# A change to a kernel

A Trainium2 kernel in raw Bass. Each change is traced through the code before it is run; then its result is given, and at the end why.

## The inputs

From the reference program:

~~~python
kernel_name = 'mk_prb_d1_jaxref_r8_8be2cf'
~~~

The reference program's inputs, by name, type and shape:

~~~text
L0_attn_x: float32 [16, 256, 128]
L0_attn_W_kv: float32 [128, 32]
L0_attn_g_kv: float32 [32]
L0_attn_W_kdec: float32 [32, 128]
L0_attn_W_vdec: float32 [32, 128]
L0_attn_W_q: float32 [128, 64]
L0_attn_W_qdec: float32 [64, 128]
L0_attn_W_krope: float32 [128, 512]
L0_attn_W_qrope: float32 [64, 512]
L0_attn_W_o: float32 [128, 128]
L0_ffn_Wg: float32 [128, 8]
L0_ffn_W1: float32 [8, 128, 512]
L0_ffn_b1: float32 [8, 512]
L0_ffn_W2: float32 [8, 512, 128]
L0_ffn_b2: float32 [8, 128]
L0_ffn_Ws1: float32 [128, 512]
L0_ffn_bs1: float32 [512]
L0_ffn_Ws2: float32 [512, 128]
L0_ffn_bs2: float32 [128]
~~~

## The kernel

This version passes the check below. Parts that the changes do not touch are left out, as marked.

~~~python
import math
from contextlib import ExitStack
import concourse.bass as bass
from concourse import mybir
F32 = mybir.dt.float32
F32R = mybir.dt.float32r
BF16 = mybir.dt.bfloat16
I32 = mybir.dt.int32
U32 = mybir.dt.uint32
ALU = mybir.AluOpType
ACT = mybir.ActivationFunctionType
AX = mybir.AxisListType
P = 128
B, T, C = 16, 256, 128
NT = T // P
TILES = B * NT
H, DC, DR = 16, 8, 32
D = DC + DR
HD = H * DC
RKV, RQ = 32, 64
E, F = 8, 512
FC = F // P
NE = E + 1
SCALE = float(D) ** -0.5
NEG = -1.0e30
KQ = 3 * D
KK = KQ + 2
V_SLOTS = 3
# ... lines 29 to 35 stand in the diff
STEPS = 4
PH = 2 * HG
ROW = PH * D
MAX_AT, NEG_AT, SC_AT = 14, 18, 22
TURN_AT = {3: (1, 0), 0: (2, 1), 1: (2, 2), 2: (2, 3)}
FIRST, LAST = -7, NG + 7
HL_SLOTS, X_SLOTS, P_SLOTS = 3, 3, 2 * HG
HL_SLOT = NT * PH * KQ
def known(b):
    return 0 <= b < B
def group(g):
    return 0 <= g < NG
def heads_of(g):
    first = 8 * (g % PER // 2) + g % 2
    return slice(first, min(first + 8, H), 2)
def head_of(g, n):
    return 8 * (g % PER // 2) + 2 * n + g % 2
def staged(t, s, at):
    g, n = divmod(STEPS * t + s - at, HG)
    return (g, n) if group(g) else (None, n)
def begun(t, s, at):
    g, n = staged(t, s, at)
    return g if n == 0 else None
def out_batch(t):
    return (t - 10) // PER if t % PER == 2 and known((t - 10) // PER) else None
def added_batch(t):
    return (t - 11) // PER if t % PER == 3 and known((t - 11) // PER) else None
# ... lines 63 to 71 stand in the diff
    if s == 2 and group(t - 6) and (t - 6) % 2 == 1:
        return t - 6
    return None
def units_at(t, s):
    units = []
    g, n = staged(t, s, MAX_AT)
# ... lines 78 to 82 left out
    g = begun(t, s, NEG_AT)
    if g is not None:
        units.append((g, ("n",)))
    if s == 1 and out_batch(t) is not None:
        units.append((out_batch(t), ("o",)))
    if s == 3 and out_batch(t) is not None:
        units.append((out_batch(t), ("w",)))
    return units
B_BANKS = 3
UNIT_NO = {}
for _t in range(FIRST, LAST + 1):
    for _s in range(STEPS):
        for _unit in units_at(_t, _s):
            UNIT_NO[_unit] = len(UNIT_NO)
UNITS = len(UNIT_NO)
def bank_of(k):
    return k % B_BANKS
# ... lines 100 to 110 left out
GT = 8
GROUPS = TILES // GT
SEGS = GROUPS * E
READY = [2 * GT * P * (q + 1) // SLOTS + E - 1 for q in range(GROUPS)]
ADD_AT = {17: ((0, 0),), 18: ((0, 1),), 19: ((1, 0),), 20: ((1, 1),), 21: ((2, 0),), 22: ((2, 1),), 23: ((3, 0),),
          24: ((3, 1),), 25: ((4, 0), (4, 1)), 26: ((5, 0),), 27: ((5, 1),), 28: ((6, 0),), 29: ((6, 1),),
# ... lines 117 to 131 stand in the diff
def at_least(eng, sem, value):
    if value <= 0:
        return
    eng.wait_ge(sem, value)
class Chain:
    def __init__(self, eng, sem, b, per_batch):
        self.eng, self.sem, self.b, self.per, self.n = eng, sem, b, per_batch, 0
    def add(self, ins):
        self.n += 1
        ins.then_inc(self.sem, 1)
        return self.n
    def need(self, n=None):
        self.eng.wait_ge(self.sem, self.b * self.per + (self.n if n is None else n))
def build(nc, x, W_kv, g_kv, W_kdec, W_vdec, W_q, W_qdec, W_krope, W_qrope, W_o,
# ... lines 146 to 148 left out
    parts_d = nc.dram_tensor("xn_parts", (P, 2, B * T), F32R).ap()
# ... lines 150 to 152 left out
    with ExitStack() as ctx:
        def sb(name, shape, dt):
            return ctx.enter_context(nc.sbuf_tensor(name, shape, dt))
        def sem(name):
            return ctx.enter_context(nc.semaphore(name))
# ... lines 158 to 166 left out
        wqa = sb("wqa", [2 * RQ, H, D], F32R)
        wqb = sb("wqb", [2 * RQ, H, D], F32R)
# ... lines 169 to 185 left out
        unit = sb("unit", [P, H], F32)
# ... lines 187 to 189 left out
        smt = sb("smt", [P, NT, SMW], F32)
        sq = sb("sq", [P, NT, RKV], F32)
        ss = sb("ss", [P, NT], F32)
        rs = sb("rs", [P, NT], F32)
        qs = sb("qs", [P, NT, 2, RQ], F32R)
        ks = sb("ks", [P, NT, 3, RKV], F32R)
        qsT = sb("qsT", [2 * RQ, NT, P], F32R)
        ksT = [sb(f"ksT_{n}", [3 * RKV, NT, P], F32R) for n in range(2)]
# ... lines 198 to 201 left out
        oT = sb("oT", [P, T], F32)
# ... lines 203 to 223 left out
        before = sb("before", [P, P], BF16)
# ... lines 225 to 235 left out
        cmp_gt, cmp_eq = (tables[:, i * GT * E * E // 2:(i + 1) * GT * E * E // 2].bitcast(BF16)
# ... lines 237 to 258 left out
        PR = ctx.enter_context(nc.psum_tensor("projections", [P, 1024], F32))
        later = [ctx.enter_context(nc.psum_tensor(f"bank{i}", [P, 512], F32)) for i in range(2, 8)]
        banks = [PR[:, 0:512], PR[:, 512:1024]] + [bank[:, :] for bank in later]
        B_PS, ST_PS, PV_PS = (banks[2], banks[3], banks[7]), banks[4:6], banks[6]
# ... lines 263 to 272 left out
        def stacked(g, i):
            odd, j = divmod(i, NT)
            return QK[0:KQ, g // PER % 2, g % 2, heads_of(g // 2 * 2 + odd), j * P:(j + 1) * P]
# ... lines 276 to 298 left out
        s_rstd = sem("deviation_inverted")
        s_ms = sem("mean_square_ready")
        s_rs = sem("mean_square_inverted")
        s_xh = sem("xn_high_ready")
        s_xl = sem("xn_low_ready")
# ... lines 304 to 309 stand in the diff
        s_turned = sem("projections_rotated")
        s_v = sem("values_ready")
        s_rot = sem("rotation_added")
        s_hi = sem("heads_high_ready")
        s_lo = sem("heads_low_ready")
        s_bfill = sem("ring_bank_filled")
        s_bfree = [sem(f"ring_bank{i}_read") for i in range(B_BANKS)]
# ... lines 317 to 321 left out
        s_pv = sem("group_values_done")
# ... lines 323 to 333 left out
        s_pos = sem("places_counted")
# ... lines 335 to 340 left out
        s_sc = [sem(f"rows{q}_scattered") for q in range(GROUPS)]
# ... lines 342 to 386 left out
        def stacks_turned(b):
            return afills["k", b]
        def beats():
            return [(t, s) for t in range(FIRST, LAST + 1) for s in range(STEPS)]
        def ring_empty(eng):
            for i in range(B_BANKS):
                eng.wait_ge(s_bfree[i], (UNITS - 1 - i) // B_BANKS + 1)
        @block.sync
        def _(sp):
# ... lines 396 to 399 left out
            sp.dma_start(raw_sm[:, 0:RKV], W_kv).then_inc(s_wsm, 16)
            sp.dma_start(raw_sm[:, RKV:RKV + RQ], W_q).then_inc(s_wsm, 16)
            sp.dma_start(raw_sm[:, RKV + RQ:SMW], Wg).then_inc(s_wsm, 16)
            sp.dma_start(raw_kr, W_krope).then_inc(s_wkr, 16)
            for n in range(2):
                sp.dma_start(raw_qr[n * RQ:(n + 1) * RQ, :], W_qrope).then_inc(s_wq, 16)
                sp.dma_start(raw_qd[n * RQ:(n + 1) * RQ, :], W_qdec).then_inc(s_wq, 16)
# ... lines 407 to 412 left out
            for par in range(2):
                sp.dma_start(QK[KQ:KK, par, 1, :, :].rearrange("p h t -> p (h t)").bitcast(F32)
                             .rearrange("p (n c) -> p n c", c=512),
                             pflat[0:2, 0:512].unsqueeze(1).to_broadcast([2, 8, 512])).then_inc(s_ones, 16)
# ... lines 417 to 427 left out
            def place_maxima(g, part):
# ... lines 429 to 432 left out
                else:
                    sp.wait_ge(s_bfree[bank_of(k)], freed(k))
                sp.dma_start(QK[KQ + part:KQ + part + 1, g // PER % 2, 0, heads_of(g), :].bitcast(F32),
                             mT[part][:, g % 2, :].bitcast(F32)).then_inc(s_mrow[g % 2], 16)
# ... lines 437 to 441 left out
            def store_weights(e):
                sp.wait_ge(s_whi, 2 * (e + 1))
                sp.wait_ge(s_wlo, 2 * (e + 1))
                for part in range(2):
                    sp.dma_start(w_d[e, :, part, :].bitcast(F32), w_split[part][:, :].bitcast(F32)).then_inc(s_wst, 16)
                if e + 1 < NE:
                    load_raw(e + 1)
            def fill(row):
                sp.dma_start(rows_d[bass.ds(row, SLOTS), :].rearrange("(p i) c -> p i c", i=4),
                             zeros[:, :].unsqueeze(1).to_broadcast([P, 4, C])).then_inc(s_fill, 16)
# ... lines 452 to 456 left out
            def load_shared(n):
                if n == 0:
                    sp.wait_ge(s_bfill, UNIT_NO[NG - 1, ("t", 3)] + 1)
                    for i in range(X_SLOTS):
                        sp.wait_ge(s_xst[i], 16 * ((B - 1 - i) // X_SLOTS + 1))
# ... lines 462 to 495 left out
            sp.wait_ge(s_pfill, NG)
# ... lines 497 to 543 left out
        def _(pool):
# ... lines 545 to 553 left out
            memset(unit[:, :], 1.0).then_inc(s_mask, 1)
# ... lines 555 to 562 left out
            def preset_router():
# ... lines 564 to 569 left out
                nc.gpsimd.affine_select(out=tri8[:, :, :], in_=tri8[:, :, :], compare_op=ALU.is_gt, fill=0.0,
                                        base=0, pattern=[[1, E], [-1, E]], channel_multiplier=0).then_inc(s_late, 1)
                nc.gpsimd.affine_select(out=before[:, :], in_=before[:, :], compare_op=ALU.is_gt, fill=0.0,
# ... lines 573 to 577 left out
            def take_low(g):
                pool.wait_ge(s_hi, g + 1)
                nc.gpsimd.tensor_tensor(low_of(g), rotated(g), high_of(g)[:, :, 0:D], ALU.subtract).then_inc(s_lo, 1)
            def split_weights(e, part):
                raw, high = w_raw[:, part * F:(part + 1) * F], w_split[part][:, 0:F]
                if part == 0:
                    pool.wait_ge(s_wl, 32 * (e + 1))
                    at_least(pool, s_wst, 32 * e)
# ... lines 586 to 591 stand in the diff
                if s == 2 and group(t):
                    add_turned(t)
                b = batch_at(t, -6)
                if s == 0 and b is not None:
                    pool.wait_ge(s_var, b + 1)
                    nc.gpsimd.tensor_tensor(rstd[:, :], rstd[:, :], mhalf[:, :], ALU.pow).then_inc(s_rstd, 1)
# ... lines 598 to 600 left out
                    for j in range(NT):
                        i = b * NT + j
                        nc.gpsimd.tensor_scalar(xn[:, i, :], xres[:, i, :], mv[:, j, 0:1], rstd[:, j:j + 1],
                                                ALU.subtract, ALU.mult).then_inc(s_xn, 1)
                b = batch_at(t, -3)
# ... lines 606 to 611 stand in the diff
                    preset_router()
                for part in range(2):
                    if s == 3 and weights_at(t, 1 + 2 * part) is not None:
                        split_weights(weights_at(t, 1 + 2 * part), part)
                q, picks = scatters_at(t) if s == 0 else (None, ())
# ... lines 617 to 627 left out
            for q in range(GROUPS):
                for n in range(2):
                    pool.wait_ge(s_yst[n], 16 * ((READY[q] + 1 - n) // 2))
                for t in range(q * GT, (q + 1) * GT):
                    if q < GROUPS - 1:
# ... lines 633 to 642 left out
        def _(sc):
            act_f = nc.scalar.activation
            for dst, src in ((raw_kv[:, 0:HD], W_kdec), (raw_kv[:, HD:2 * HD], W_vdec),
                             (g_rep, g_kv.rearrange("(r a) -> r a", a=1))):
                for n in range(3):
                    sc.dma_start(dst[n * RKV:(n + 1) * RKV, :], src).then_inc(s_wkv, 16)
            sc.dma_start(table[:, :], rope).then_inc(s_rope, 16)
            sc.wait_ge(s_const, 4)
            act_f(identr[:, :], ident[:, :], ACT.Copy).then_inc(s_cast, 1)
            act_f(identb[:, :], ident[:, :], ACT.Copy).then_inc(s_cast, 1)
            sc.wait_ge(s_wsm, 16 * 3)
            act_f(wsm[:, 0:SMW], raw_sm, ACT.Copy).then_inc(s_whc, 1)
            def copy_query_weights():
                sc.wait_ge(s_wkr, 16)
                act_f(wkr[:, 0, :, :], raw_kr.rearrange("p (h d) -> p h d", h=H), ACT.Copy).then_inc(s_whc, 1)
                sc.wait_ge(s_wq, 16 * 4)
                act_f(wqa[:, :, 0:DC], raw_qd.rearrange("p (h d) -> p h d", h=H), ACT.Copy).then_inc(s_whc, 1)
                act_f(wqa[:, :, DC:D], raw_qr.rearrange("p (h d) -> p h d", h=H), ACT.Copy).then_inc(s_whc, 1)
            def read_biases():
                sc.wait_ge(s_biasT, 1)
                act_f(bias[:, 0:NE * FC + E], banks[2][:, 0:NE * FC + E], ACT.Copy).then_inc(s_bias, 1)
                act_f(bias[:, NE * FC + E:], banks[2][:, NE * FC + E:NE * FC + NE], ACT.Copy, scale=0.1)\
                    .then_inc(s_bias, 1)
            def exponential(g, n):
                sc.wait_ge(s_st, HG * g + n + 1)
                at_least(sc, s_pv, g - 1)
                act_f(prob[:, g % 2 * HG + n, :], ST_PS[n % 2][:, 0:3 * P], ACT.Exp, scale=SCALE).then_inc(s_exp, 1)
            def put_stack(g, i):
                k = UNIT_NO[g, ("t", i)]
                sc.wait_ge(s_bfill, k + 1)
                act_f(stacked(g, i), B_PS[bank_of(k)][0:KQ, :].rearrange("p (h t) -> p h t", h=HG), ACT.Copy)\
                    .then_inc(s_bfree[bank_of(k)], 1)
            def put_max(g):
                k = UNIT_NO[g, ("n",)]
                sc.wait_ge(s_bfill, k + 1)
                at_least(sc, s_mrow[g % 2], 32 * (g // 2))
                act_f(mT[0][:, g % 2, :], B_PS[bank_of(k)][0:HG, 0:T], ACT.Copy).then_inc(s_mhi, 1)
            def read_values(g):
                sc.wait_ge(s_turned, g + 1)
                at_least(sc, s_pv, g // PER * PER - PER * (V_SLOTS - 1))
                first = 8 * (g % PER // 2)
                for odd in range(2):
                    act_f(vaug[:, g // PER % V_SLOTS, :, first + odd:first + PH:2, 2 * DC * odd:2 * DC * odd + DC],
                          prs[:, :, ROW:ROW + PH * DC].rearrange("p j (n a d) -> p j n a d", a=2, d=DC)[:, :, :, odd, :],
                          ACT.Copy).then_inc(s_v, 1)
            def part_heads(g):
                sc.wait_ge(s_rot, g + 1)
                if g >= HL_SLOTS:
                    sc.wait_ge(s_bfill, UNIT_NO[g - HL_SLOTS, ("t", 3)] + 1)
                act_f(high_of(g).rearrange("p m (a d) -> p m a d", a=2),
                      rotated(g).unsqueeze(2).to_broadcast([P, NT * PH, 2, D]), ACT.Copy).then_inc(s_hi, 1)
            for t, s in beats():
                if (t, s) == (-6, 1):
# ... lines 696 to 707 stand in the diff
                    at_least(sc, s_xst[b % X_SLOTS], 16 * (b // X_SLOTS))
                    at_least(sc, s_pfill, PER * (b - X_SLOTS + 1))
                    act_f(xhl[b % X_SLOTS][:, 0, :], banks[0][:, 0:T], ACT.Copy).then_inc(s_xh, 1)
# ... lines 711 to 726 stand in the diff
                if group(t - lag):
                    put_stack(t - lag, i)
                if s == 2 and group(t) and t % 2:
                    read_values(t)
                if s == 3 and pair_at(t) is not None:
                    pair = pair_at(t)
# ... lines 733 to 742 stand in the diff
                if s == 0 and q is not None:
                    sc.wait_ge(s_rt, q + 1)
                    act_f(pr[:, :, :], pr[:, :, :], ACT.Exp).then_inc(s_exr, 1)
            def block_high(m):
                if not is_routed(m):
                    return
                sc.wait_ge(s_xt, PASSES[m][1] + 1)
                at_least(sc, s_l1, (m - 1) * FC)
                act_f(xT[m % 2][:, 0, :], banks[6][:, :], ACT.Copy).then_inc(s_xth, 1)
# ... lines 752 to 757 left out
            def activate(m):
                if m >= NP:
                    return
                if m == 2:
                    sc.wait_ge(s_bsel, 1)
                for c in range(FC):
                    sc.wait_ge(s_l1, m * FC + c + 1)
                    at_least(sc, s_alo, (m - 1) * FC + c + 1)
                    act_f(act[c], banks[c][:, :], ACT.Silu, bias=bias_of(m, c)).then_inc(s_act[c], 1)
                    for d in ((), (0,), (1,), ())[c]:
                        if d == 0:
                            at_least(sc, s_l2, m - 1)
                        sc.wait_ge(s_act[d], m + 1)
                        act_f(aparts[:, m % 2, 0, d, :], act[d], ACT.Copy).then_inc(s_ahi[d], 1)
            def add_bias(m):
                sc.wait_ge(s_l2, m + 1)
                at_least(sc, s_tr, m - 1)
                act_f(yT[m % 2], banks[4 + m % 2][:, :], ACT.Identity, scale=1.0 if is_routed(m) else 0.1,
# ... lines 776 to 784 left out
        def _(dve):
# ... lines 786 to 789 left out
            def split_small():
                dve.wait_ge(s_whc, 1)
                V.tensor_tensor(wsm[:, P:P + SMW], raw_sm, wsm[:, 0:SMW], ALU.subtract).then_inc(s_wsplit, 1)
            def split_rope():
                dve.wait_ge(s_whc, 2)
                V.tensor_tensor(wkr[:, 1, :, :], by_head(raw_kr), wkr[:, 0, :, :], ALU.subtract).then_inc(s_wsplit, 1)
# ... lines 796 to 801 left out
            def split_keys():
# ... lines 803 to 807 left out
                V.tensor_copy(flat_kv[0:2 * RKV, :], raw_kv[0:2 * RKV, :]).then_inc(s_wsplit, 1)
                steps.need()
                V.tensor_tensor(flat_kv[rows3, :], raw_kv[rows3, :], kv_hi[rows3, :], ALU.subtract).then_inc(s_wsplit, 1)
                dve.wait_ge(s_wsplit, 6)
            def list_constants():
# ... lines 813 to 815 left out
                steps.add(V.tensor_scalar(ebase[:, :], seg_no[:, 0:E], float(CAP), None, ALU.mult))
                steps.add(V.tensor_scalar(steps_c[:, :], seg_no[:, 0:E], float(SLOTS), None, ALU.mult))
                steps.add(V.tensor_copy(expert_no[:, 0:SEGS].rearrange("p (q e) -> p q e", e=E),
                                        seg_no[:, 0:E].unsqueeze(1).to_broadcast([P, GROUPS, E])))
# ... lines 820 to 822 left out
            def normalise(b, steps):
                i = b * NT
                at_least(dve, c_a, b * SMALL_STEPS)
                at_least(dve, s_xn, b * NT)
                for n, (first, end) in enumerate(X_PARTS):
# ... lines 828 to 837 left out
            def small_products(b, steps):
                low = banks[1][:, :].rearrange("p (j c) -> p j c", j=NT)
                dve.wait_ge(s_smh, b + 1)
                at = slice(b * NT, (b + 1) * NT)
                steps.add(V.tensor_tensor(lg[:, at, :], low[:, :, P + RKV + RQ:P + SMW], smt[:, :, RKV + RQ:SMW], ALU.add))
                steps.add(V.tensor_tensor(smt[:, :, 0:RKV + RQ], low[:, :, P:P + RKV + RQ],
                                          smt[:, :, 0:RKV + RQ], ALU.add))
                steps.need()
                kv, qc = smt[:, :, 0:RKV], smt[:, :, RKV:RKV + RQ]
                steps.add(V.tensor_tensor(sq[:, :, :], kv, kv, ALU.mult))
                if b:
                    dve.wait_ge(s_afill, stacks_turned(b - 1))
                steps.add(V.tensor_copy(qs[:, :, 0, :], qc))
                steps.need()
# ... lines 852 to 866 stand in the diff
                V.tensor_tensor(r[g % 2][:, :, :], prs[:, :, 0:ROW], cos_t, ALU.mult)
            def rotate_turned(g):
                rope_part = prs[:, :, 0:ROW].rearrange("p j (h d) -> p j h d", d=D)[:, :, :, DC:D]
                turned = t2[g % 2][:, :, :].rearrange("p (j h) d -> p j h d", j=NT)
                hh = DR // 2
                V.tensor_tensor(turned[:, :, :, 0:hh], rope_part[:, :, :, hh:DR], sin_t[:, :, :, 0:hh], ALU.mult)
                V.tensor_tensor(turned[:, :, :, hh:DR], rope_part[:, :, :, 0:hh], sin_t[:, :, :, hh:DR], ALU.mult)\
                    .then_inc(s_turned, 1)
            def head_max(g, n):
                k = UNIT_NO[g, ("m", n)]
                dve.wait_ge(s_bfill, k + 1)
                V.tensor_reduce(mx[:, g % 2, 0:3, n], B_PS[bank_of(k)][:, 0:3 * P].rearrange("p (a c) -> p a c", a=3),
                                AX.X, ALU.max, negate=True).then_inc(s_bfree[bank_of(k)], 1)
            def negative_max(g):
                for n in range(HG):
                    k = UNIT_NO[g, ("m", n)]
                    if n == HG - 1 or bank_of(UNIT_NO[g, ("m", n)]) != bank_of(UNIT_NO[g, ("m", HG - 1)]):
                        dve.wait_ge(s_bfree[bank_of(k)], freed(k))
                if g >= 2:
                    dve.wait_ge(s_bfill, UNIT_NO[g - 2, ("n",)] + 1)
                V.tensor_reduce(mx[:, g % 2, 3, :], mx[:, g % 2, 0:2, :].rearrange("p a n -> p n a"), AX.X, ALU.min)\
                    .then_inc(s_nm, 1)
            def low_max(g):
                k = UNIT_NO[g, ("n",)]
                dve.wait_ge(s_mhi, g + 1)
                V.tensor_tensor(mT[1][:, g % 2, :], B_PS[bank_of(k)][0:HG, 0:T], mT[0][:, g % 2, :], ALU.subtract)\
                    .then_inc(s_bfree[bank_of(k)], 1)
            def norm_pair(pair):
                ps = PV_PS[:, T:2 * T].rearrange("p (j h c) -> p j h c", j=NT, c=2 * DC)
                dve.wait_ge(s_bk, pair + 1)
                at_least(dve, s_on, pair)
                V.reciprocal(inv_sum[:, :, :], ps[:, :, :, DC]).then_inc(c_c, 1)
                dve.wait_ge(c_c, pair + 1)
                if pair >= 2:
                    dve.wait_ge(s_bfill, UNIT_NO[pair // 2 - 1, ("w",)] + 1)
                V.tensor_tensor(oT[:, :].rearrange("p (j a h d) -> p j a h d", j=NT, a=2, d=DC)[:, :, pair % 2, :, :],
                                ps[:, :, :, 0:DC], inv_sum[:, :, :].unsqueeze(3).to_broadcast([P, NT, 2 * HG, DC]),
                                ALU.mult).then_inc(s_on, 1)
            router_steps = Chain(dve, c_rt, 0, 0)
            def router(q, part):
                steps = router_steps
                ts = slice(q * GT, (q + 1) * GT)
                bc = lambda t: t.unsqueeze(2).to_broadcast([P, GT, E])
                twice = lambda t: t.unsqueeze(2).to_broadcast([P, GT, 2, E])
                top, tot, inv = rsm[:, 0, :], rsm[:, 1, :], rsm[:, 2, :]
                if part == 0:
                    dve.wait_ge(c_a, 4 * (q + 1) * SMALL_STEPS)
# ... lines 914 to 918 left out
                    V.tensor_tensor(pr[:, :, :], lg[:, ts, :], bc(top), ALU.subtract).then_inc(s_rt, 1)
                elif part == 1:
                    dve.wait_ge(s_exr, q + 1)
                    steps.add(V.tensor_reduce(tot, pr[:, :, :], AX.X, ALU.add))
                    steps.need()
                    steps.add(V.reciprocal(inv, tot))
# ... lines 925 to 945 stand in the diff
                    steps.add(V.tensor_scalar(picked[:, :, :], rank[:, :, :], 2.0, None, ALU.is_lt))
                    steps.need()
# ... lines 948 to 960 stand in the diff
                    steps.need()
                    steps.add(V.tensor_tensor(wgt[:, ts, :], two[:, :, :], inv.unsqueeze(2).to_broadcast([P, GT, 2]), ALU.mult))
                    steps.need()
                else:
                    dve.wait_ge(s_pos, q + 1)
                    if q == GROUPS - 1:
                        steps.add(V.tensor_copy(found, banks[0][:, GT * E:GT * E + SEGS].rearrange("p (q e) -> p q e", e=E)))
                    V.tensor_tensor(rank[:, :, :], banks[0][:, 0:GT * E].rearrange("p (i e) -> p i e", i=GT),
                                    ebase[:, :].unsqueeze(1).to_broadcast([P, GT, E]), ALU.add).then_inc(s_posr, 1)
                    dve.wait_ge(s_posr, q + 1)
                    steps.add(V.tensor_tensor(prod[:, :, :, :], is2[:, :, :, :], twice(rank[:, :, :]), ALU.mult))
# ... lines 972 to 975 left out
                    if q == GROUPS - 1:
# ... lines 977 to 979 left out
            def list_blocks():
# ... lines 981 to 988 left out
                upto = take(GROUPS + 1, E)
                size, start, end, first = (take(GROUPS, E) for _ in range(4))
                before_q, shift, seg, no, row = take(GROUPS), take(SEGS + 1), take(NB), take(NB), take(NB)
                moved, place, turned, step, limit = take(2 * TILES), take(2 * TILES), take(SEGS), take(SEGS), take(SEGS)
                chosen, second = take(NB, E), take(NB, E)
                at = used[0]
                deep = take(GROUPS, E, E)
# ... lines 996 to 1002 left out
                dve.wait_ge(s_idx, GROUPS)
# ... lines 1004 to 1054 left out
                steps.add(V.tensor_tensor(parts, chosen.unsqueeze(2).to_broadcast([P, NB, FC, E]),
                                          bias[:, 0:E * FC].rearrange("p (e c) -> p c e", c=FC).unsqueeze(1)
                                          .to_broadcast([P, NB, FC, E]), ALU.mult))
                steps.add(V.tensor_tensor(second, chosen, each(bias[:, NE * FC:NE * FC + E], E), ALU.mult))
                steps.need()
                yield
                dve.wait_ge(s_sc[GROUPS - 1], 16 * 2 * GT)
                steps.add(V.tensor_reduce(bsel[:, :, 0:FC], parts, AX.X, ALU.add))
                V.tensor_reduce(bsel[:, :, FC:FC + 1], second.unsqueeze(2), AX.X, ALU.add).then_inc(s_bsel, 1)
                yield
                by_e = lambda t: t.rearrange("p q e -> p e q")
                steps.add(V.tensor_copy(turned.rearrange("p (e q) -> p e q", q=GROUPS),
                                        by_e(shift[:, 0:SEGS].rearrange("p (q e) -> p q e", e=E))))
                steps.add(V.scalar_tensor_tensor(out=limit.rearrange("p (e q) -> p e q", q=GROUPS), in0=by_e(upto[:, 0:GROUPS, :]),
                                                 scalar=float(SLOTS), in1=ebase[:, :].unsqueeze(2).to_broadcast([P, E, GROUPS]),
                                                 op0=ALU.mult, op1=ALU.add))
                steps.need()
                steps.add(V.tensor_scalar(step[:, 0:1], turned[:, 0:1], -1.0, None, ALU.mult))
                steps.add(V.tensor_tensor(step[:, 1:SEGS], turned[:, 0:SEGS - 1], turned[:, 1:SEGS], ALU.subtract))
                used[0] = at
                passed = take(2 * TILES, SEGS)
                over = lambda t: t.unsqueeze(1).to_broadcast([P, 2 * TILES, SEGS])
                steps.need()
                steps.add(V.tensor_tensor(passed, place.unsqueeze(2).to_broadcast([P, 2 * TILES, SEGS]), over(limit), ALU.is_ge))
                steps.need()
                steps.add(V.tensor_tensor(passed, passed, over(step), ALU.mult))
                steps.need()
                steps.add(V.tensor_reduce(moved, passed, AX.X, ALU.add))
                steps.need()
                steps.add(V.tensor_tensor(moved, moved, place, ALU.add))
                steps.need()
                V.tensor_copy(out_at[:, :, :].rearrange("p t k -> p (t k)"), moved).then_inc(s_back, 1)
            small = {b: Chain(dve, c_a, b, SMALL_STEPS) for b in range(B)}
            listing = list_blocks()
# ... lines 1089 to 1103 stand in the diff
                    split_small()
                if (t, s) == (-6, 1):
                    split_rope()
                if (t, s) == (-5, 0):
                    split_query()
# ... lines 1109 to 1113 left out
                b = batch_at(t, -6)
                if s == 3 and b is not None:
                    dve.wait_ge(s_xh, b + 1)
                    V.tensor_tensor(xhl[b % X_SLOTS][:, 1, :], banks[0][:, 0:T], xhl[b % X_SLOTS][:, 0, :], ALU.subtract)\
                        .then_inc(s_xl, 1)
# ... lines 1119 to 1130 stand in the diff
                if s == 0 and added_batch(t) is not None:
                    b = added_batch(t)
                    k = UNIT_NO[b, ("w",)]
                    dve.wait_ge(s_bfill, k + 1)
# ... lines 1135 to 1144 stand in the diff
                if not is_routed(m):
                    return
                dve.wait_ge(s_xth, PASSES[m][1] + 1)
                V.tensor_tensor(xT[m % 2][:, 1, :], banks[6][:, :], xT[m % 2][:, 0, :], ALU.subtract).then_inc(s_xtl, 1)
            def activation_low(m):
                if m >= NP:
                    return
                for c in range(FC):
                    high = aparts[:, m % 2, 0, c, :]
                    if c >= 2:
                        dve.wait_ge(s_act[c], m + 1)
                        at_least(dve, s_l2, m - 1)
                        V.tensor_copy(high, act[c]).then_inc(s_ahi[c], 1)
                    dve.wait_ge(s_ahi[c], m + 1)
                    V.tensor_tensor(aparts[:, m % 2, 1, c, :], act[c], high, ALU.subtract).then_inc(s_alo, 1)
            def read_out(m):
                dve.wait_ge(s_tr, m + 1)
                turned = banks[7][:, :].rearrange("p (i c) -> p i c", i=4)
                kind, i = PASSES[m]
                if kind == "r":
                    at_least(dve, s_yst[i % 2], 16 * (i // 2))
# ... lines 1166 to 1171 left out
            def add_experts(c, k):
# ... lines 1173 to 1178 left out
                for t in range(4 * c, 4 * c + 4):
                    ins = V.scalar_tensor_tensor(out=xres[:, t, :], in0=gy[:, t, k, :], scalar=wgt[:, t, k:k + 1],
                                                 in1=xres[:, t, :], op0=ALU.mult, op1=ALU.add)
# ... lines 1182 to 1197 left out
        def _(pe):
# ... lines 1199 to 1201 left out
            def bank_free(k):
                if k >= B_BANKS:
                    pe.wait_ge(s_bfree[bank_of(k)], freed(k - B_BANKS))
            def project(g):
# ... lines 1206 to 1212 left out
                if b_s is not None:
                    pe.wait_ge(c_a, b_s * SMALL_STEPS + 7)
                if b_k is not None:
                    pe.wait_ge(s_smT, 2 * (b_k + 1))
                if g == 0:
                    pe.wait_ge(s_smT, 2)
                    pe.wait_ge(s_xl, 2)
                if group_at(g - 1, POS_AT) is not None:
                    pe.wait_ge(s_posr, group_at(g - 1, POS_AT) + 1)
# ... lines 1222 to 1235 left out
                ins.then_inc(s_pfill, 1)
            def turn_parted(g, i):
# ... lines 1238 to 1245 left out
                ins.then_inc(s_bfill, 1)
            def scores_for_max(g, n):
# ... lines 1248 to 1250 left out
                if n == 0:
                    for side in range(2):
                        for j in range(NT):
                            i = UNIT_NO[g // 2 * 2 + side, ("t", g % 2 * NT + j)]
                            pe.wait_ge(s_bfree[bank_of(i)], freed(i))
# ... lines 1256 to 1259 left out
                mm(diag, identb[:, :], mask_qk[:, :].unsqueeze(1).to_broadcast([P, 2, P]), start=False, stop=True,
                   skip_group_check=True).then_inc(s_bfill, 1)
            def turn_maxima(g):
# ... lines 1263 to 1267 left out
                ins.then_inc(s_bfill, 1)
# ... lines 1269 to 1279 left out
            def group_values(g):
# ... lines 1281 to 1284 left out
                pe.wait_ge(s_exp, HG * (g + 1))
# ... lines 1286 to 1288 left out
                for n in range(HG):
                    ins = mm(PV_PS[n * VW:(n + 1) * VW, P:T], vaug[:, slot, 1, head_of(g, n), :],
                             prob[:, g % 2 * HG + n, 0:P], start=False, stop=not first, skip_group_check=True)
                ins.then_inc(s_pv, 1)
            def turn_pair(pair):
                pe.wait_ge(s_ev, pair + 1)
                for j in range(NT):
                    ins = nc.tensor.transpose(PV_PS[:, T + j * P:T + (j + 1) * P], heads_out[:, j * P:(j + 1) * P], ident[:, :])
                ins.then_inc(s_bk, 1)
            def turn_normed(b):
                k = UNIT_NO[b, ("o",)]
                pe.wait_ge(s_on, 2 * (b + 1))
                bank_free(k)
                for j in range(NT):
                    ins = nc.tensor.transpose(B_PS[bank_of(k)][:, j * P:(j + 1) * P], oT[:, j * P:(j + 1) * P], ident[:, :])
                ins.then_inc(s_bfill, 1)
            def output_projection(b):
                k, o = UNIT_NO[b, ("w",)], UNIT_NO[b, ("o",)]
                if b == 0:
                    pe.wait_ge(s_wo, 16)
                pe.wait_ge(s_bfree[bank_of(o)], freed(o))
                bank_free(k)
                for j in range(NT):
                    ins = mm(B_PS[bank_of(k)][:, j * P:(j + 1) * P], oT[:, j * P:(j + 1) * P], wo[:, :], start=True, stop=True)
                ins.then_inc(s_bfill, 1)
            def turn_rows(b, t):
                pe.wait_ge(s_xn, NT * (b + 1))
                at_least(pe, s_turned, t + 1)
                for j in range(NT):
                    ins = nc.tensor.transpose(banks[0][:, j * P:(j + 1) * P], xn[:, b * NT + j, :], ident[:, :])
                ins.then_inc(s_afill, 1)
            def small_rows(b, t):
                if b == 0:
                    pe.wait_ge(s_wsplit, 1)
                pe.wait_ge(s_xl, b + 1)
                at_least(pe, s_turned, t + 1)
                for j in range(NT):
                    for a in range(2):
                        ins = mm(banks[1][:, j * T:(j + 1) * T], xhl[b % X_SLOTS][:, a, j * P:(j + 1) * P], wsm[:, :],
# ... lines 1328 to 1334 stand in the diff
                                        qs[:, j, :, :].rearrange("p a r -> p (a r)"), identr[:, :])
                for j in range(NT):
                    ins = nc.tensor.transpose(banks[1][0:3 * RKV, (NT + j) * P:(NT + j + 1) * P].bitcast(F32R),
                                              ks[:, j, :, :].rearrange("p a r -> p (a r)"), identr[:, :])
                ins.then_inc(s_afill, 1)
            def count_places(q, t):
                pe.wait_ge(s_sel, q + 1)
                pe.wait_ge(s_turned, t + 1)
                ps = banks[0][:, 0:GT * E]
                mm(ps, before[:, :], picked[:, :, :].rearrange("p i e -> p (i e)"), start=True, stop=True, skip_group_check=True)
                for i in range(GT - 1):
                    mm(ps[:, (i + 1) * E:], every[:, :], picked[:, i, :].unsqueeze(1).to_broadcast([P, GT - 1 - i, E]),
                       start=False, stop=True, skip_group_check=True)
                ins = mm(ps, every[:, :], carry[:, q, :].unsqueeze(1).to_broadcast([P, GT, E]), start=False, stop=True,
                         skip_group_check=True)
                if q == GROUPS - 1:
                    ins = mm(banks[0][:, GT * E:GT * E + SEGS], every[:, :],
                             carry[:, 1:GROUPS + 1, :].rearrange("p q e -> p (q e)"), start=True, stop=True,
                             skip_group_check=True)
                ins.then_inc(s_pos, 1)
            def turn_block(m):
# ... lines 1356 to 1359 left out
                at_least(pe, s_xtl, r)
                for i in range(4):
                    ins = nc.tensor.transpose(banks[6][:, i * P:(i + 1) * P], xb[r % 2][:, i, :], ident[:, :])
# ... lines 1363 to 1380 left out
            for t, s in beats():
                if (t, s) == (-4, 3):
                    pe.wait_ge(s_wb, 16 * 4)
                    nc.tensor.transpose(banks[2][:, 0:NE * FC + NE], braw, ident[0:NE * FC + NE, 0:NE * FC + NE])\
# ... lines 1385 to 1405 left out
                g = begun(t, s, NEG_AT)
                if g is not None:
                    turn_maxima(g)
                if s == 1 and out_batch(t) is not None:
                    turn_normed(out_batch(t))
                if s == 2:
                    if batch_at(t, -2) is not None:
                        turn_stacks(batch_at(t, -2), t)
                    if batch_at(t, -4) is not None:
                        small_rows(batch_at(t, -4), t)
                    if batch_at(t, -6) is not None:
                        turn_rows(batch_at(t, -6), t)
                    if group_at(t, POS_AT) is not None:
# ... lines 1419 to 1425 stand in the diff
            ring_empty(pe)
            hidden(0, range(2, FC))
            pe.wait_ge(s_exp, H * B)
            pe.wait_ge(s_on, 2 * B)
            def expert_out(m):
                out_ps, w2, (kind, n) = banks[4 + m % 2], second_of(m), PASSES[m]
                if kind == "r":
                    pe.wait_ge(s_w2[n % 2], 16 * (n // 2 + 1))
                at_least(pe, s_yt, m - 1)
                for c in range(FC):
                    pe.wait_ge(s_ahi[c], m + 1)
                    for part in range(2):
                        mm(out_ps[:, :], w2[:, part * F + c * P:part * F + (c + 1) * P], aparts[:, m % 2, 0, c, :],
                           start=(c == 0 and part == 0), stop=False)
# ... lines 1440 to 1444 left out
            def turn_out(m):
                pe.wait_ge(s_yt, m + 1)
                at_least(pe, s_ye, m)
                for i in range(4):
                    ins = nc.tensor.transpose(banks[7][:, i * P:(i + 1) * P], yT[m % 2][:, i * P:(i + 1) * P], ident[:, :])
# ... lines 1450 to 1486 left out
~~~

## The check

Each version is built for the chip and then run in the instruction-level simulator with its race detector on. The run must end, and the outputs must be finite and agree with the reference within bounds. A version can fail by a data race, a semaphore race, a deadlock, NaN or inf, wrong values, a read of memory that it has not written, or a refusal by the build. The simulator fills memory that was never written with NaN and refuses most reads of bytes that still belong to an earlier tile.

## Change 1, to the kernel above

~~~diff
--- before.py
+++ after.py
@@ -29,7 +29,7 @@
 VW = 32
 SMW = RKV + RQ + E
 LN_EPS, RMS_EPS, TOP_EPS = 1e-5, 1e-6, 1e-9
-SMALL_STEPS = 13
+SMALL_STEPS = 10
 HG = 4
 PER = H // HG
 NG = B * PER
@@ -63,9 +63,11 @@
 def batch_at(t, beat):
     b, rest = divmod(t - beat, PER)
     return b if rest == 0 and known(b) else None
-def group_at(t, beat):
-    q, rest = divmod(t - beat, 4 * PER)
-    return q if rest == 0 and 0 <= q < B // 4 else None
+def group_at(t, beats_at):
+    for q, beat in enumerate(beats_at):
+        if t == 4 * PER * q + beat:
+            return q
+    return None
 def values_at(t, s):
     if s == 0 and group(t - 7) and (t - 7) % 2 == 0:
         return t - 7
@@ -117,15 +119,21 @@
           30: ((7, 0), (7, 1))}
 STORE_AT = {19: 0, 21: 1, 27: 2, 28: 3, 29: 4, 30: 5}
 TABLE = 2 * GT * E * E // 2
-ROUTE_AT = {0: (9, 2), 1: (10, 1), 2: (10, 3), 3: (11, 1), 4: (11, 3), 6: (12, 3), 5: (13, 2)}
-EXP_AT, POS_AT = 10, 12
+SPREAD = ((8, 3), (10, 3), (11, 0), (11, 3), (12, 0), (12, 2), (14, 3), (15, 3), (18, 3), (19, 0))
+DENSE = ((8, 3), (9, 3), (10, 0), (10, 3), (11, 0), (11, 2), (11, 3), (12, 3), (13, 0), (13, 3))
+EXP_AT, POS_AT = (10, 10, 10, 9), (15, 15, 15, 12)
+LIST_AT = ((62, 3), (63, 1), (63, 3), (64, 3), (65, 1), (65, 3), (66, 3), (69, 3))
 X_PARTS = ((0, 2), (2, 8), (8, 20), (20, 32))
 def weights_at(t, beat):
     e, rest = divmod(t - beat, 4)
     return e if rest == 0 and 0 <= e < NE else None
+def router_parts_at(t, s):
+    return [(q, part) for q in range(GROUPS) for part, (beat, step) in enumerate(SPREAD if q < GROUPS - 1 else DENSE)
+            if (t, s) == (4 * PER * q + beat, step)]
 def scatters_at(t):
-    if 13 <= t < 61:
-        return (t - 13) // 16, ((t - 13) % 16,)
+    if 16 <= t < 61:
+        q, i = divmod(t - 16, 16)
+        return q, tuple(range(2 * i, 2 * i + 2)) if i < 3 else tuple(range(3 + i, 4 + i)) if i < 13 else ()
     if 61 <= t < 69:
         return GROUPS - 1, (2 * (t - 61), 2 * (t - 61) + 1)
     return None, ()
@@ -304,6 +312,7 @@
         s_xst = [sem(f"xn_parts{i}_stored") for i in range(X_SLOTS)]
         s_smh = sem("small_high_read")
         s_small = sem("small_stacks_ready")
+        s_kv = sem("scaled_keys_ready")
         s_smT = sem("small_stacks_turned")
         s_afill = sem("small_bank_filled")
         s_pfill = sem("projections_done")
@@ -586,6 +595,18 @@
                 nc.gpsimd.tensor_tensor(high, raw, unit[:, 0:1].to_broadcast([P, F]), ALU.mult).then_inc(s_whi, 1)
                 pool.wait_ge(s_whi, 2 * e + part + 1)
                 nc.gpsimd.tensor_tensor(w_split[part][:, F:2 * F], raw, high, ALU.subtract).then_inc(s_wlo, 1)
+            def small_stacks(b):
+                kv, qc = smt[:, :, 0:RKV], smt[:, :, RKV:RKV + RQ]
+                pool.wait_ge(s_rs, b + 1)
+                nc.gpsimd.tensor_tensor(kv, kv, rs[:, :].unsqueeze(2).to_broadcast([P, NT, RKV]), ALU.mult)\
+                    .then_inc(s_kv, 1)
+                nc.gpsimd.tensor_tensor(qs[:, :, 1, :], qc, qs[:, :, 0, :], ALU.subtract).then_inc(s_small, 1)
+                pool.wait_ge(s_kv, 2 * b + 1)
+                nc.gpsimd.tensor_tensor(ks[:, :, 0:3:2, :], kv.unsqueeze(2).to_broadcast([P, NT, 2, RKV]),
+                                        unit[:, 0:1].unsqueeze(2).unsqueeze(3).to_broadcast([P, NT, 2, RKV]), ALU.mult)\
+                    .then_inc(s_kv, 1)
+                pool.wait_ge(s_kv, 2 * b + 2)
+                nc.gpsimd.tensor_tensor(ks[:, :, 1, :], kv, ks[:, :, 0, :], ALU.subtract).then_inc(s_small, 1)
             for t, s in beats():
                 if s == 1 and group(t - 1):
                     take_low(t - 1)
@@ -606,6 +627,7 @@
                 if s == 0 and b is not None:
                     pool.wait_ge(s_ms, b + 1)
                     nc.gpsimd.tensor_tensor(rs[:, :], rs[:, :], mhalf[:, :], ALU.pow).then_inc(s_rs, 1)
+                    small_stacks(b)
                 if (t, s) == (-5, 0):
                     preset_values()
                 if (t, s) == (-2, 1):
@@ -696,12 +718,23 @@
                     copy_query_weights()
                 if (t, s) == (-3, 0):
                     sc.wait_ge(s_init, 2)
+                if s == 2 and out_batch(t) is not None:
+                    k = UNIT_NO[out_batch(t), ("o",)]
+                    sc.wait_ge(s_bfill, k + 1)
+                    act_f(oT[:, :], B_PS[bank_of(k)][:, 0:T], ACT.Copy).then_inc(s_bfree[bank_of(k)], 1)
                 g = begun(t, s, NEG_AT + 1)
                 if g is not None:
                     put_max(g)
                 g, n = staged(t, s, SC_AT)
                 if g is not None:
                     exponential(g, n)
+                b = batch_at(t, -2)
+                if s == 3 and b is not None:
+                    sc.wait_ge(s_afill, stacks_turned(b))
+                    at_least(sc, s_pfill, PER * b - 1)
+                    act_f(qsT[:, :, :], banks[1][:, 0:T].rearrange("p (j t) -> p j t", j=NT), ACT.Copy).then_inc(s_smT, 1)
+                    act_f(ksT[b % 2][:, :, :], banks[1][0:3 * RKV, T:2 * T].rearrange("p (j t) -> p j t", j=NT),
+                          ACT.Copy).then_inc(s_smT, 1)
                 b = batch_at(t, -6)
                 if s == 3 and b is not None:
                     sc.wait_ge(s_afill, rows_turned(b))
@@ -711,16 +744,9 @@
                 b = batch_at(t, -4)
                 if s == 3 and b is not None:
                     sc.wait_ge(s_afill, small_done(b))
-                    at_least(sc, s_small, b)
+                    at_least(sc, s_small, 2 * b)
                     act_f(smt[:, :, :], banks[1][:, :].rearrange("p (j c) -> p j c", j=NT)[:, :, 0:SMW],
                           ACT.Copy).then_inc(s_smh, 1)
-                b = batch_at(t, -2)
-                if s == 3 and b is not None:
-                    sc.wait_ge(s_afill, stacks_turned(b))
-                    at_least(sc, s_pfill, PER * b - 1)
-                    act_f(qsT[:, :, :], banks[1][:, 0:T].rearrange("p (j t) -> p j t", j=NT), ACT.Copy).then_inc(s_smT, 1)
-                    act_f(ksT[b % 2][:, :, :], banks[1][0:3 * RKV, T:2 * T].rearrange("p (j t) -> p j t", j=NT),
-                          ACT.Copy).then_inc(s_smT, 1)
                 if s == 0 and group(t - 1):
                     part_heads(t - 1)
                 lag, i = TURN_AT[s]
@@ -733,10 +759,6 @@
                     sc.wait_ge(s_pv, 2 * pair + 2)
                     at_least(sc, s_bk, pair)
                     act_f(heads_out[:, :], PV_PS[:, 0:T], ACT.Copy).then_inc(s_ev, 1)
-                if s == 2 and out_batch(t) is not None:
-                    k = UNIT_NO[out_batch(t), ("o",)]
-                    sc.wait_ge(s_bfill, k + 1)
-                    act_f(oT[:, :], B_PS[bank_of(k)][:, 0:T], ACT.Copy).then_inc(s_bfree[bank_of(k)], 1)
                 if (t, s) == (-2, 1):
                     read_biases()
                 q = group_at(t, EXP_AT)
@@ -852,15 +874,6 @@
                 steps.add(V.tensor_reduce(ss[:, :], sq[:, :, :], AX.X, ALU.add))
                 steps.need()
                 V.tensor_scalar(rs[:, :], ss[:, :], 1.0 / RKV, RMS_EPS, ALU.mult, ALU.add).then_inc(s_ms, 1)
-            def small_stacks(b, steps):
-                kv, qc = smt[:, :, 0:RKV], smt[:, :, RKV:RKV + RQ]
-                dve.wait_ge(s_rs, b + 1)
-                steps.add(V.tensor_tensor(kv, kv, rs[:, :].unsqueeze(2).to_broadcast([P, NT, RKV]), ALU.mult))
-                steps.need()
-                steps.add(V.tensor_copy(ks[:, :, 0:3:2, :], kv.unsqueeze(2).to_broadcast([P, NT, 2, RKV])))
-                steps.need()
-                steps.add(V.tensor_tensor(ks[:, :, 1, :], kv, ks[:, :, 0, :], ALU.subtract))
-                V.tensor_tensor(qs[:, :, 1, :], qc, qs[:, :, 0, :], ALU.subtract).then_inc(s_small, 1)
             def rotate(g):
                 dve.wait_ge(s_pfill, g + 1)
                 at_least(dve, s_lo, g - 1)
@@ -925,21 +938,24 @@
                     steps.need()
                     steps.add(V.tensor_tensor(pr[:, :, :], pr[:, :, :], bc(inv), ALU.mult))
                     steps.need()
-                elif part == 2:
+                elif part in (2, 3):
                     mine = pr[:, :, :].unsqueeze(3).to_broadcast([P, GT, E, E])
                     other = pr[:, :, :].unsqueeze(2).to_broadcast([P, GT, E, E])
-                    steps.add(V.tensor_tensor(cmp_gt[:, :, :, :], other, mine, ALU.is_gt))
-                    steps.add(V.tensor_tensor(cmp_eq[:, :, :, :], other, mine, ALU.is_equal))
-                    steps.need()
-                elif part == 3:
+                    if part == 2:
+                        steps.add(V.tensor_tensor(cmp_gt[:, :, :, :], other, mine, ALU.is_gt))
+                    else:
+                        steps.add(V.tensor_tensor(cmp_eq[:, :, :, :], other, mine, ALU.is_equal))
+                    steps.need()
+                elif part == 4:
                     steps.add(V.tensor_tensor(cmp_eq[:, :, :, :], cmp_eq[:, :, :, :],
                                               tri8[:, :, :].unsqueeze(1).to_broadcast([P, GT, E, E]), ALU.mult))
                     steps.need()
                     steps.add(V.tensor_tensor(cmp_gt[:, :, :, :], cmp_gt[:, :, :, :], cmp_eq[:, :, :, :], ALU.add))
                     steps.need()
+                elif part == 5:
                     steps.add(V.tensor_reduce(rank[:, :, :], cmp_gt[:, :, :, :], AX.X, ALU.add))
                     steps.need()
-                elif part == 4:
+                elif part == 6:
                     for k in range(2):
                         steps.add(V.tensor_scalar(is2[:, :, k, :], rank[:, :, :], float(k), None, ALU.is_equal))
                     at_least(dve, s_pos, q)
@@ -948,13 +964,14 @@
                     steps.add(V.tensor_reduce(count[:, :], picked[:, :, :].rearrange("p i e -> p e i"), AX.X, ALU.add))
                     steps.need()
                     V.tensor_tensor(carry[:, q + 1, :], carry[:, q, :], count[:, :], ALU.add).then_inc(s_sel, 1)
-                elif part == 5:
+                elif part == 8:
                     steps.add(V.tensor_tensor(prod[:, :, :, :], is2[:, :, :, :], twice(pr[:, :, :]), ALU.mult))
                     steps.need()
                     steps.add(V.tensor_reduce(two[:, :, :], prod[:, :, :, :], AX.X, ALU.add))
                     steps.need()
                     steps.add(V.tensor_tensor(tot, two[:, :, 0], two[:, :, 1], ALU.add))
                     steps.need()
+                elif part == 9:
                     steps.add(V.tensor_scalar(tot, tot, TOP_EPS, None, ALU.add))
                     steps.need()
                     steps.add(V.reciprocal(inv, tot))
@@ -1089,15 +1106,14 @@
             for t, s in beats():
                 if s == 1 and group(t):
                     rotate(t)
-                g = begun(t, s, NEG_AT)
+                g = begun(t, s, NEG_AT + 1)
                 if g is not None:
-                    negative_max(g)
+                    low_max(g)
                 g, n = staged(t, s, MAX_AT)
                 if g is not None:
                     head_max(g, n)
-                g = begun(t, s, NEG_AT + 1)
-                if g is not None:
-                    low_max(g)
+                    if n == HG - 1:
+                        negative_max(g)
                 if s == 1 and group(t):
                     rotate_turned(t)
                 if (t, s) == (-7, 3):
@@ -1119,12 +1135,9 @@
                 b = batch_at(t, -4)
                 if s == 3 and b is not None:
                     small_products(b, small[b])
+                    assert small[b].n == SMALL_STEPS, small[b].n
                 if s == 0 and pair_at(t - 1) is not None:
                     norm_pair(pair_at(t - 1))
-                b = batch_at(t, -3)
-                if s == 2 and b is not None:
-                    small_stacks(b, small[b])
-                    assert small[b].n == SMALL_STEPS, small[b].n
                 b = batch_at(t, -7)
                 if s == 3 and b is not None:
                     normalise(b, small[b])
@@ -1135,10 +1148,9 @@
                     at = slice(b * NT, (b + 1) * NT)
                     V.tensor_tensor(xres[:, at, :], B_PS[bank_of(k)][:, 0:T].rearrange("p (j c) -> p j c", j=NT),
                                     xres[:, at, :], ALU.add).then_inc(s_bfree[bank_of(k)], 1)
-                for part, (beat, step) in ROUTE_AT.items():
-                    if s == step and group_at(t, beat) is not None:
-                        router(group_at(t, beat), part)
-                if 64 <= t < 68 and s in (1, 3):
+                for q, part in router_parts_at(t, s):
+                    router(q, part)
+                if (t, s) in LIST_AT:
                     next(listing, None)
             ring_empty(dve)
             def block_low(m):
@@ -1328,7 +1340,7 @@
                                  start=(a == 0), stop=(a == 1))
                 ins.then_inc(s_afill, 1)
             def turn_stacks(b, t):
-                pe.wait_ge(s_small, b + 1)
+                pe.wait_ge(s_small, 2 * (b + 1))
                 at_least(pe, s_turned, t + 1)
                 for j in range(NT):
                     nc.tensor.transpose(banks[1][:, j * P:(j + 1) * P].bitcast(F32R),
@@ -1419,7 +1431,7 @@
                         count_places(group_at(t, POS_AT), t)
                 if s == 3 and out_batch(t) is not None:
                     output_projection(out_batch(t))
-                if (t, s) == (LAST - 2, 0):
+                if (t, s) == (LAST - 2, 3):
                     pe.wait_ge(s_turned, NG)
                     pe.wait_ge(s_v, NG)
                     hidden(0, range(0, 2))
~~~

### Trace

1. Hunks in diff order:
- SMALL_STEPS 13→10 (c_a numbering).
- group_at takes a tuple per group.
- SPREAD/DENSE replace ROUTE_AT; EXP_AT, POS_AT and LIST_AT change; scatters_at is respread.
- New semaphore s_kv. Pool gets small_stacks (smt, rs, qs, ks, unit; s_kv, s_small), called after the pow.
- ScalarE: the oT and qsT/ksT copies move earlier in the beat; the s_small wait becomes 2*b.
- DVE: small_stacks removed, router parts split to ten, negative_max moved into head_max's step, low_max first, LIST_AT.
- PE: s_small waits 2*(b+1); count_places moves with POS_AT (banks[0]); hidden(0) moves to step 3.

2. SMALL_STEPS. The removed DVE function had three `steps.add` (kv, ks copy, ks subtract), so 13−3 = 10. The `assert small[b].n == SMALL_STEPS` now follows small_products. normalise(b+1) runs at 4b−3 step 3, after small_products(b) at 4b−4 step 3. small_products prints lg, smt add, sq, qs copy and the ss reduce: 5, leaving 5 for normalise. Then project's `+7` is still the two steps that read banks[1], whose numbers did not move. Consistent.

3. Pool inputs. kv, qc and qs[...,0,:] come from DVE; the last of them is followed by `steps.need()` before the rs write that raises s_ms. Pool waits s_ms b+1, writes rs, then `pool.wait_ge(s_rs, b + 1)`. Do ks and qs still belong to PE's transpose of batch b−1? DVE waited `s_afill, stacks_turned(b - 1)` before the qs copy, hence before s_ms. That covers Pool's writes too.

4. Pool internals. kv is scaled in place (s_kv 2b+1), ks high waits 2b+1, ks low waits 2b+2. First batch: 1, 2; batch 7: 15, 16; batch 15: 31, 32. s_small gains two per batch, and all three readers use the doubled total: 2b for smt reuse, 2(b+1) for the transpose. rs of batch b+1 is written by DVE only after s_smh b+2, which ScalarE gives after s_small 2(b+1). No overlap remains.

5. Operands. kv.unsqueeze(2) broadcasts to [P,2,2,32]; unit[:,0:1] with two unsqueezes is [P,1,1,1] to the same shape; output ks[:,:,0:3:2,:] is [P,2,2,32]. All are SBUF, legal for Pool. unit is a Pool memset with s_mask; whether Pool waited for it before beat −3 is in left-out lines. No verdict is drawn from it.

6. Router part 0 at (8,3)+16q waits c_a ≥ 40(q+1). For q=0 batch 3's small_products is at beat 8 step 3, earlier in the same DVE step: c_a reaches 40. For q=3: beat 56, batch 15, 160. Exp is at 10 step 0 (9 for q=3: beat 57), before part 1 at (10,3) or (9,3). Parts 8 and 9 end at 19, before the next part 0 at 24. Part 7 is the only one to reach the `else`. No cycle.

7. Scatters. q=0: beats 16..18 give 0..5, beats 19..28 give 6..15; beats 29..31 give none. q=2 covers 48..60. q=3: beats 61..68 give 0..15. Each group's list of 16 is complete, and part 7 comes at 15, 31, 47 and 60, one beat before. LIST_AT has eight entries, as many as before; the aliases of its scratch are left out.

8. negative_max(g) now runs at step number 4g+17 instead of 4g+18. Its guard needs the maxima turn of g−2, filled at 4g+10. ScalarE's put_max and DVE's low_max remain at 4g+19. The oT copy at (t,2) needs only the fill from (t,1). The qsT copy waits pfill 4b−1, which project(4b−2) gives in that same beat. These close.

9. count_places. It was at beats 12+16q, all even; it is now at 15, 31, 47 and 60. Who else uses banks[0] then? turn_rows is at 4b−6 (even), so not in 15. But ScalarE has `if s == 2 and group(t) and t % 2: read_values(t)`, which reads `prs[:, :, ROW:ROW + PH * DC]`. ROW = 8·40 = 320, so for j=0 it reads columns 320..383 of banks[0] (all of j=0 lies in the first 512 columns of PR), all partitions.

10. Beat 15, step 2. ScalarE: `sc.wait_ge(s_turned, g + 1)` with g=15, i.e. 16, plus an old s_pv wait; then two ACT copies reading banks 0 and 1. PE: `pe.wait_ge(s_sel, q + 1)` = 1 and `pe.wait_ge(s_turned, t + 1)` = 16, then `mm(ps, before...)` into banks[0][:, 0:64], eight further matmuls after it. Both are released by the same DVE increment, rotate_turned(15). s_sel came from DVE at (14,3), normally before it.

11. Does another line order them? count_places is printed whole and has no s_v wait. read_values raises s_v only at its end, and nothing makes it wait for s_pos. Could an earlier PE wait in step 2 imply it? ScalarE issues read_values(15) after step 2's put_stack, so any ring-bank release it gives up to there precedes the read; PE's turn in (15,2) needs releases of units already filled, which are consumed in earlier steps. The middle PE lines of the beat are left out, but the even-beat users turn_rows and small_rows also guard with s_turned alone, which suffices only while no value read is in that beat.

12. Is it a conflict when the columns differ? The Trainium skill's PSUM page says TensorE writing and ScalarE reading one bank × quadrant at once raises PSUM_COLLISION even at disjoint columns, and that reads return wrong data. Here the quadrants are all four. It repeats at 31 and 47; beat 60 is even and clean. A later project(16) waits s_posr, which protects the counts but not read_values against count_places.

13. Rest of PE: `hidden(0, range(0, 2))` at (69,3) follows waits for s_turned and s_v at NG. All value reads are finished there.

14. Ranking: the Pool move, step counts and schedules hold on the printed lines. The unordered pair in banks[0] at beat 15, PE write against ScalarE's value read, is expected in every schedule since both hang on the same s_turned value. The forecast is a PSUM bank conflict reported as a data race, with a residual chance that a left-out wait orders them.

Verdict before the run: it fails with a data race (chance of passing: 14 in 100).

### Result

The version failed with a data race.

~~~text
PsumBankConflict: PSUM bank conflict (core 0): Activation READ(projections) and the earlier PE WRITE(projections) both use PSUM bank 0, partitions 0-31, and nothing orders them: the earlier instruction is PE instruction #788 and engine Activation is only synchronized with PE instructions through #769.
Prior Instruction I-9635 :  PE Matmult out=[dt.float32@projections_set:[[1024, 128], [1, 64]]] in=[dt.bfloat16@carry_set:[[40, 128], [0, 8], [1, 8]], dt.bfloat16@every_set:[[128, 128], [1, 128]]] start_tensor_calc=False stop_tensor_calc=True tile_size=(128, 128) tile_position=(0, 0)  update:S[places_counted]++1
Current Instruction I-3234 : ACT Activation wait:S[group_values_done]>=4 out=[dt.float32@vaug_set+256:[[3072, 128], [512, 2], [64, 4], [1, 8]]] in=[dt.float32@projections_set+320:[[1024, 128], [512, 2], [16, 4], [1, 8]], 0, 1, 0] func=ActivationFunctionType.Copy  update:S[values_ready]++1
~~~

## Trying a fix

Steps 9 to 12 name this pair: I-9635 is the `carry` matmul of `count_places`, I-3234 the `projections_set+320` read of `read_values(15)`, which waits `group_values_done` 4. With two `s_v` increments per odd beat, `count_places` needs 16 at beat 15, generally `t + t % 2`.

~~~diff
--- before.py
+++ after.py
@@ -1352,4 +1352,5 @@
             def count_places(q, t):
                 pe.wait_ge(s_sel, q + 1)
+                pe.wait_ge(s_v, t + t % 2)
                 pe.wait_ge(s_turned, t + 1)
                 ps = banks[0][:, 0:GT * E]
~~~

The wait asks for 16, 32, 48 and 60, exactly the value reads issued through each counting beat, so bank 0 is read before PE writes it. The DVE read of the counts follows through `s_pos`. ScalarE needs only `s_turned`, old `s_pv` and fills of that step or earlier, so a cycle is unlikely, although PE's middle lines are left out. The main risk is a second fault in the moved Pool work or in the list scratch. Chance of passing: 77 in 100.

The patched version passed the check.

The pass confirms that the missing order in bank 0 was the fault and that the new wait closes no cycle; the patched version was not run on a chip. The wait cures the fault and keeps all of the change. It gives up the overlap of the counts with the value reads in beats 15, 31 and 47. At beat 60 it names reads of earlier beats only. The try's list of what ScalarE needs is too short: in step 2 of beat 15 `exponential` comes before the value read and also waits for `s_st`, and for an `s_pv` count that is raised in that same beat. The PE lines that raise `s_st` are left out, so that no cycle closes there rests on the run.

## Why change 1 failed

The rule that decides the case is in the Trainium skill's PSUM page: two engines conflict on one bank and quadrant even at disjoint columns. On the chip, where the two accesses overlap in time, the run would end with an error status and the read would get mostly wrong data.

The kernel before the change counted at beats 12, 28, 44 and 60. `read_values` runs on odd beats only, so no value read shared a counting beat, and `count_places` passed without a wait for `s_v`. The value reads of earlier beats are ordered before the counts through `s_mhi`, for which `low_max` waits, and then `s_turned`.

The trace in hindsight. The forecast was right. Steps 9 to 11 decided it: the odd beat, the shared `s_turned` value and the missing `s_v` wait.

Step 4 is false in "all three readers use the doubled total": the printed code has two, ScalarE's `at_least(sc, s_small, 2 * b)` and PE's `pe.wait_ge(s_small, 2 * (b + 1))`. Step 11 is false in "raises s_v only at its end": each of the two copies raises it.

Step 5 left open whether Pool waited for `unit`. Step 7 left the listing's scratch open, and step 11 could not see the middle PE lines of the beat. The message settles the last of these: nothing orders the pair. The patched version keeps Pool's small stacks and the listing's schedule, and its run met no fault there.

To carry over. When a PSUM access moves to another beat of a schedule, list every other engine whose accesses to that bank, in the same quadrants, can now fall beside it, whatever their columns. Check that one side waits for the other, directly or through a chain of waits, since two waits on the same third engine's semaphore value give no order.
